# A change to a kernel

A Trainium2 kernel in raw Bass. Each change is traced through the code before it is run; then its result is given, and at the end why.

## The inputs

From the reference program:

~~~python
kernel_name = 'mk_gnn_resnorm_d2_gnn_r8_8b49ae'
~~~

The reference program's inputs, by name, type and shape:

~~~text
x: float32 [12500, 64]
src: int32 [400000]
dst: int32 [400000]
edge_attr_32: float32 [400000, 32]
L0_gnn_W1n: float32 [64, 128]
L0_gnn_b1n: float32 [128]
L0_gnn_W2n: float32 [128, 64]
L0_gnn_b2n: float32 [64]
L0_gnn_W1e: float32 [32, 64]
L0_gnn_b1e: float32 [64]
L0_gnn_W2e: float32 [64, 64]
L0_gnn_b2e: float32 [64]
L0_gnn_res_w: float32 [1]
L0_gnn_dp_scale: float32 [1]
L0_gnn_gamma: float32 [64]
L0_gnn_beta: float32 [64]
L1_gnn_W: float32 [64, 64]
L1_gnn_b: float32 [64]
~~~

## The kernel

This version passes the check below. Parts that the changes do not touch are left out, as marked.

~~~python
import concourse.bass as bass
from concourse import mybir
from contextlib import ExitStack
def gnn_two_layers(nc, x, src, dst, src_t, dst_t, edge_attr, W1n, b1n, W2n, b2n, W1e, b1e, W2e, b2e,
                   res_w, dp_scale, gamma, beta, W, b, out):
    f32, i32, bf16, u8 = mybir.dt.float32, mybir.dt.int32, mybir.dt.bfloat16, mybir.dt.uint8
    ALU, ACT, AX = mybir.AluOpType, mybir.ActivationFunctionType, mybir.AxisListType
    P = 128
    N, D = x.shape
    E, DE = src.shape[0], W1e.shape[0]
    HN = W1n.shape[1]
    EPS = 1e-5
    SLOPE = 0.1
    K = 25
    GE = K * P
    G = E // GE
    assert G * GE == E and HN == P and D == 64 and DE == 32
    B = -(-N // P)
    NL = N - (B - 1) * P
# ... lines 20 to 34 stand in the diff
    IG = 7
    BG = B // IG
    RING = 4
# ... lines 38 to 48 left out
    ctx = ExitStack()
    with ctx:
        def sb(name, shape, dt=f32):
            return ctx.enter_context(nc.sbuf_tensor(name, shape, dt))
        def sem(name):
            return ctx.enter_context(nc.semaphore(name))
        node_rows = nc.dram_tensor("node_rows", [BP * P, D], f32).ap()
        counts = nc.dram_tensor("counts", [RB * P, PITCH], u8).ap()
        hop_parts = nc.dram_tensor("hop_parts", [BP * P, 3 * D], bf16).ap()
# ... lines 58 to 67 stand in the diff
        work = arena[:, TAB_W:TAB_W + WORK_W]
        rows = arena[:, TAB_W + WORK_W:TAB_W + WORK_W + ROWS_W].rearrange("p (q k f) -> p q k f", q=2, k=K)
        dst_i = arena[:, TAB_W + WORK_W + ROWS_W:].bitcast(i32).rearrange("p (g k) -> p g k", k=K)
# ... lines 71 to 76 left out
            .rearrange("p (a b n) -> p a b n", a=RING, n=P)
        U = sb("U", [P, BP, D])
# ... lines 79 to 92 stand in the diff
        weight = sb("weight", [P, T], u8)
        X_flat = X[:, :, :].rearrange("p b f -> p (b f)")
        U_flat = U[:, :, :].rearrange("p b f -> p (b f)")
        left = X_flat[0:8, 0:GE // 2].bitcast(bf16)
        right = X_flat[0:8, GE // 2:GE].bitcast(bf16)
        same = [X_flat[:, GE:GE + K * P // 2].bitcast(bf16).rearrange("p (k e) -> p k e", k=K),
                U_flat[:, 4096:4096 + K * P // 2].bitcast(bf16).rearrange("p (k e) -> p k e", k=K)]
        ZW = COLS // 4
# ... lines 101 to 107 stand in the diff
        ident = sb("ident", [P, P])
        upper_f = sb("upper_f", [P, P])
        ones_b = sb("ones_b", [P, P], bf16)
        zeros_b = sb("zeros_b", [1, 512], bf16)
# ... lines 112 to 125 left out
        w1e = sb("w1e", [P, 2, P])
        w2e = sb("w2e", [P, 2, D])
        b1e_c = sb("b1e_c", [P, 1])
# ... lines 129 to 137 left out
        scale = sb("scale", [P, 1])
# ... lines 139 to 144 left out
        rng_i = sb("rng_i", [P, 2], i32)
        row0 = sb("row0", [P, 1])
        seg_f = sb("seg_f", [P, NS])
        seg_i = sb("seg_i", [1, 2, NS], i32)
        seg_w = sb("seg_w", [1, 2, NS])
        end_i = sb("end_i", [P, K], i32)
# ... lines 151 to 157 stand in the diff
        row_t = tab[:, 0:T].bitcast(i32)
        tile_no = arena[:, TAB_W + WORK_W:TAB_W + WORK_W + T].bitcast(i32)
        whole = work[:, 0:GE].bitcast(i32)
        norms = X_flat[:, 0:GE]
        digit = [H_all[:, :, :].rearrange("p b f -> p (b f)")[:, a * GE // 2:(a + 1) * GE // 2].bitcast(bf16)
                 for a in range(3)]
# ... lines 164 to 170 stand in the diff
        s_const = sem("constants_made")
        s_wzero = sem("weight_tiles_zeroed")
        s_load = sem("weights_loaded")
        s_xld = sem("x_loaded")
        s_ids = sem("indices_loaded")
        s_dg = sem("dst_groups_loaded")
# ... lines 177 to 182 stand in the diff
        s_xTs = sem("x_transpose_copied")
        s_n1 = sem("node_layer1_done")
        s_nb = sem("node_bias_done")
        s_nl = sem("node_leaky_done")
        s_n2 = sem("node_layer2_done")
        s_nc = sem("node_rows_copied")
        s_nst = sem("node_rows_stored")
        s_ea = [sem(f"edge_features_in{q}") for q in range(2)]
        s_idx = [sem(f"src_indices_in{q}") for q in range(2)]
        s_ix6 = [sem(f"dst_indices_in{q}") for q in range(2)]
# ... lines 193 to 198 stand in the diff
        s_gsrc = sem("src_groups_loaded")
# ... lines 200 to 217 left out
        s_same = sem("equal_edges_marked")
        s_eq = sem("counts_of_group_made")
# ... lines 220 to 226 left out
        s_conv = [sem(f"counts_converted{a}") for a in range(RING)]
# ... lines 228 to 231 left out
        s_rows = [[sem(f"rows_gathered{q}_{s}") for s in range(S)] for q in range(2)]
# ... lines 233 to 241 left out
        s_fin = sem("output_made")
# ... lines 243 to 253 stand in the diff
        s_used = [sem(f"visit_marks_used{s}") for s in range(S)]
        s_added = sem("visit_added")
        v2 = Visits("message")
        block = ctx.enter_context(nc.Block())
        def step(g, s):
# ... lines 259 to 268 stand in the diff
            return bank[3 + s % 2]
        def ahead(g, q, s):
# ... lines 271 to 276 stand in the diff
            for i in range(apart):
# ... lines 278 to 286 left out
        def group_before(i, g, q):
            return None if isinstance(g, int) and g == 0 else (g - 1, 1 - q)
# ... lines 289 to 294 left out
        N_LOADS = 21
        dst_flat = dst_i.rearrange("p g k -> p (g k)")
# ... lines 297 to 301 left out
        def nodes(ig):
            return slice(ig * BG, (ig + 1) * BG)
        put_to = counts.rearrange("r c -> (r c)").rearrange("(n a) -> n a", a=1)
# ... lines 305 to 391 stand in the diff
        def stores_to(a, n):
# ... lines 393 to 401 left out
        def _(e):
            e.dma_start(dst_g[0:G, :], dst.rearrange("(g e) -> g e", e=GE)).then_inc(s_dg, 16)
            e.dma_start(src_g[0:G, :], src.rearrange("(g e) -> g e", e=GE)).then_inc(s_gsrc, 16)
# ... lines 405 to 410 left out
                        [:, 0:G]).then_inc(s_mark0, 16)
# ... lines 412 to 419 stand in the diff
                            zero_t.unsqueeze(1).to_broadcast([P, COLS // ZW, ZW])).then_inc(s_fill0, 16)
            def load_pair(i, j, q):
                e.wait_ge(s_xT, pair_through(j - 2))
                slot = ea[:, q, 0, :].rearrange("p (b f) -> p b f", b=2)
                if isinstance(j, int) and j == NP - 1:
                    e.dma_start(slot[:, 0, :], x[(B - 2) * P:(B - 1) * P, :]).then_inc(s_xr[q], 16)
                    e.dma_start(slot[0:NL, 1, :], x[(B - 1) * P:N, :]).then_inc(s_xr[q], 16)
# ... lines 427 to 431 left out
            e.wait_ge(s_nc, pair_through(NP - 1))
            e.dma_start(node_rows.rearrange("(b p) f -> p b f", p=P), U[:, :, :]).then_inc(s_nst, 16)
            def load_group(i, g, q):
                e.wait_ge(s_l1, through(step(g - 2, S - 1)))
                e.dma_start(ea[:, q, :, :].rearrange("p s e -> p (s e)"), edge_attr[bass.ds(g * P, P), :])\
                    .then_inc(s_ea[q], 16)
                if not isinstance(i, int) or i > 0:
                    for s in range(S):
                        e.wait_ge(s_rows[q][s], i * (16 * W_OF[s]))
                        e.sem_inc(s_turn["sync"], 1)
                e.dma_start(idx[:, q, :], src[bass.ds(g * GE, GE)].rearrange("(p k) -> p k", k=K))\
                    .then_inc(s_idx[q], 16)
            def load_digits(g):
                first = e.snap(g * GE)
                e.wait_ge(s_gram, through(step(g - 1, S - 1)))
                e.sem_inc(s_turn["sync"], 1)
# ... lines 448 to 488 left out
            for seg in range(NS + 1):
                for q in range(2):
                    if seg < NS:
                        e.wait_ge(s_put[q], e.value_load(seg_i[0:1, q, seg:seg + 1], min_val=1,
                                                         max_val=16 * K * ((G + 1) // 2)))
                        e.sem_inc(s_turn["sync"], 1)
# ... lines 495 to 508 left out
            e.dma_start(out[(B - 1) * P:N, :], H[0:NL, B - 1, :]).then_inc(s_out, 16)
            e.wait_ge(s_out, 16 * (IG + 1))
        @block.gpsimd
        def _(e):
            e.memset(ident[:, :], 0.0).then_inc(s_fill, 1)
            e.memset(upper_f[:, :], 1.0).then_inc(s_fill, 1)
            e.memset(ones_b[:, :], 1.0).then_inc(s_fill, 1)
# ... lines 516 to 527 stand in the diff
                            base=0, pattern=[[-1, P]], channel_multiplier=1)
            e.affine_select(out=upper_f[:, :], in_=upper_f[:, :], compare_op=ALU.is_gt, fill=0.0,
                            base=0, pattern=[[1, P]], channel_multiplier=-1).then_inc(s_const, 1)
# ... lines 531 to 536 left out
            def gather_nodes(g):
                q = g % 2
                if g >= 2:
                    e.wait_ge(s_msg, through(step(g - 2, S - 1)))
                e.wait_ge(s_idx[q], (g // 2 + 1) * 16)
                for k in range(K):
# ... lines 543 to 545 left out
                    ).then_inc(s_rows[q][k // Q], 16)
            def put_cells(first, last):
                for t in range(first, last):
                    g = t // K
                    q = g % 2
                    if t % K == 0:
                        e.wait_ge(s_eq, g + 3)
# ... lines 553 to 579 left out
        def _(e):
            e.wait_ge(s_wzero, 1)
            loads = [(w1n[0:D, 0, :], W1n), (w1n[D:P, 1, :], W1n), (w2n[:, :], W2n),
                     (b1n_c[:, :], b1n.rearrange("(n a) -> n a", a=1)), (b2n_r[:, :], row_of(b2n, None)),
                     (w2e[0:D, 0, :], W2e), (w2e[D:P, 1, :], W2e), (b2e_f[:, :], row_of(b2e, 3)),
                     (b1e_c[0:D, :], b1e.rearrange("(n a) -> n a", a=1)),
                     (b1e_c[D:P, :], b1e.rearrange("(n a) -> n a", a=1)),
# ... lines 587 to 593 stand in the diff
                e.dma_start(to, of).then_inc(s_load, 16)
            e.sem_inc(s_xTs, 2)
            e.sem_inc(s_nb, 2)
            e.wait_ge(s_load, 16 * N_LOADS)
            def node_copies(i, j, q):
                e.wait_ge(s_xT, pair_through(j))
                e.wait_ge(s_n1, pair_through(j - 2))
                nc.scalar.activation(eaT[:, q, :], bank[0][:, q * P:(q + 1) * P],
                                     ACT.Copy).then_inc(s_xTs, 1)
                e.wait_ge(s_n1, pair_through(j))
                e.wait_ge(s_nl, pair_through(j - 2))
                nc.scalar.activation(hb[:, q, :], bank[1 + q][:, 0:2 * P], ACT.Identity,
                                     bias=b1n_c[:, :]).then_inc(s_nb, 1)
# ... lines 607 to 609 left out
            for h in range(2):
# ... lines 611 to 618 stand in the diff
                w = W_OF[s]
# ... lines 620 to 657 stand in the diff
            for n in range(3):
                deviation(n)
            def convert_counts(h, seg, ig, first, last, places=(1, 3)):
                n0 = loads_before(h, seg, ig)
                with e.Fori(first, last) as n:
                    for a in places:
                        e.wait_ge(s_a[a], (n + (n0 + 1)) * 16)
                        e.wait_ge(s_afree[a], n + (n0 + 1))
                        nc.scalar.activation(ring[:, a, :, :], raw[:, a, :, :], ACT.Copy).then_inc(s_conv[a], 1)
            def store_parts(h, ig):
                e.wait_ge(s_parts, IG * h + ig + 1)
                e.dma_start(hop_rows[:, nodes(ig), :],
                            new_parts[:, ig % 2].rearrange("p b t f -> p b (t f)")).then_inc(s_pst[ig], 16)
# ... lines 671 to 680 left out
            def copy_h2(ig, part):
                n0, n1 = BATCHES[part]
                e.wait_ge(s_hT, 2 * ig + part + 1)
                nc.scalar.activation(eaT[:, 0:n1 - n0, :].rearrange("p a e -> p (a e)"),
                                     last_bank[:, 0:(n1 - n0) * P], ACT.Copy).then_inc(s_hTs, 1)
# ... lines 686 to 701 left out
        def _(e):
# ... lines 703 to 710 left out
            def node_network(i, j, q):
                e.wait_ge(s_xr[q], (i + 1) * 16 if not (isinstance(j, int) and j == NP - 1) else (i + 2) * 16)
                e.wait_ge(s_xTs, pair_through(j - 2))
                nc.tensor.transpose(bank[0][:, q * P:(q + 1) * P],
                                    ea[:, q, 0, :], ident[:, :]).then_inc(s_xT, 1)
                e.wait_ge(s_xTs, pair_through(j))
                e.wait_ge(s_nb, pair_through(j - 2))
                for h in range(2):
                    mm = nc.tensor.matmul(bank[1 + q][:, h * P:(h + 1) * P], w1n[:, h, :],
                                          eaT[:, q, :], start=True, stop=True)
                mm.then_inc(s_n1, 1)
                e.wait_ge(s_nl, pair_through(j))
                e.wait_ge(s_nc, pair_through(j - 2))
                for h in range(2):
                    o = bank[3 + q][:, h * D:(h + 1) * D]
                    nc.tensor.matmul(o, ones_f[:, :], b2n_r[:, :], start=True, stop=False)
                    mm = nc.tensor.matmul(o, hl[:, q, h * P:(h + 1) * P], w2n[:, :], start=False, stop=True)
                mm.then_inc(s_n2, 1)
            over(e, NP, node_network)
            e.wait_ge(s_nc, pair_through(NP - 1))
# ... lines 731 to 737 left out
            nc.tensor.transpose(bank[4][:, P:P + RB], ends_2[:, 0, :], ident[0:RB, 0:RB]).then_inc(s_before, 1)
# ... lines 739 to 745 stand in the diff
                    e.wait_ge(s_f, 32 * (g + 1))
# ... lines 747 to 780 stand in the diff
            e.wait_ge(s_ea[0], 16)
            layer1(0, 0, 0)
            layer1(0, 0, 1)
            def edge_network(i, g, q):
                for s in range(S):
# ... lines 786 to 788 left out
                        layer1(*t)
# ... lines 790 to 800 stand in the diff
                    if before_it:
                        e.wait_ge(s_taken, before_it - len(hop_bank) + j + 1)
                    nc.tensor.matmul(o[:, 0:6 * D], ones_b[0:1, :], zeros_b[:, 0:6 * D], start=True, stop=False)
            def hop(h, seg, ig, first, last):
                r0 = SEGS[h][seg][0]
                n0 = loads_before(h, seg, ig)
                with e.Fori(first, last) as n:
                    for a in range(RING):
                        e.wait_ge(s_conv[a], n + (n0 + 2))
                        moving = hop_in[:, bass.ds(n * RING + (r0 + a), 1), :].rearrange("p a f -> p (a f)")
                        for b in range(BG):
                            o = hop_bank[b // 2][:, b % 2 * 3 * D:(b % 2 + 1) * 3 * D]
                            mm = nc.tensor.matmul(o, ring[:, a, b, :], moving, start=False, stop=False)
                        mm.then_inc(s_afree[a], 1)
# ... lines 815 to 835 left out
            def last_product(ig, part):
                n0, n1 = BATCHES[part]
                e.wait_ge(s_hTs, 2 * ig + part + 1)
                for n in range(n1 - n0):
                    for h in range(2):
                        o = last_bank[:, n * P + h * D:n * P + (h + 1) * D]
                        nc.tensor.matmul(o, ones_f[:, :], b_r[:, :], start=True, stop=False)
                        mm = nc.tensor.matmul(o, eaT[:, n, :], wT[:, h, :], start=False, stop=True)
                mm.then_inc(s_lin, 1)
# ... lines 845 to 866 left out
        def _(e):
            done = [0]
            def link(ins):
# ... lines 870 to 876 stand in the diff
                link(nc.vector.scalar_tensor_tensor(
# ... lines 878 to 884 stand in the diff
            nc.vector.memset(zero_t, 0.0).then_inc(s_zt, 1)
            nc.vector.memset(w1e[:, :, :], 0.0)
# ... lines 887 to 889 left out
            nc.vector.memset(ea[:, :, 0, :], 0.0).then_inc(s_wzero, 1)
            e.wait_ge(s_dg, 16)
# ... lines 892 to 898 stand in the diff
            link(nc.vector.tensor_copy(end_f[0:G, :], end_i[0:G, :]))
            link(nc.vector.tensor_tensor(end_f[0:G, :], end_f[0:G, :], tile_of[0:G, :], ALU.add))
# ... lines 901 to 909 left out
            def node_values(i, j, q):
                e.wait_ge(s_nb, pair_through(j))
                e.wait_ge(s_n2, pair_through(j - 2))
                nc.vector.scalar_tensor_tensor(out=hl[:, q, :], in0=hb[:, q, :], scalar=SLOPE,
                                               in1=hb[:, q, :], op0=ALU.mult, op1=ALU.max).then_inc(s_nl, 1)
                e.wait_ge(s_n2, pair_through(j))
                nc.vector.tensor_copy(U[:, bass.ds(j * 2, 2), :],
                                      bank[3 + q][:, 0:2 * D].rearrange("p (b f) -> p b f", f=D))\
                    .then_inc(s_nc, 1)
# ... lines 919 to 943 left out
            high = tab[0:G, 0:GE].bitcast(i32)
# ... lines 945 to 950 left out
            nc.vector.tensor_reduce(ended[0:RB, :], ends, AX.X, ALU.add).then_inc(s_endtot, 1)
            link(nc.vector.tensor_copy(ends_2[:, 0, :], ends))
            for n in range(7):
                d, now, to = 1 << n, n % 2, 1 - n % 2
# ... lines 955 to 970 left out
            link(nc.vector.tensor_scalar(seg_w[:, :, :], seg_w[:, :, :], float(16 * K), 1.0, ALU.mult, ALU.max))
# ... lines 972 to 978 stand in the diff
            for part in range(3):
                link(nc.vector.tensor_copy(b2e_p[:, part, :], b2e_f[:, :]))
                link(nc.vector.tensor_tensor(b2e_f[:, :], b2e_f[:, :], b2e_p[:, part, :], ALU.subtract))
            link(nc.vector.tensor_scalar(b2e_3[:, :], b2e_p[:, 0, :], ident[0:3, 0:1], None, ALU.mult))
            for part in range(1, 3):
                link(nc.vector.scalar_tensor_tensor(
                    out=b2e_3[:, :], in0=b2e_p[:, part, :], scalar=ident[0:3, part:part + 1],
                    in1=b2e_3[:, :], op0=ALU.mult, op1=ALU.add))
            e.sem_inc(s_b3, 1)
# ... lines 988 to 1025 stand in the diff
            nc.vector.memset(X[:, B - 1, :], 0.0).then_inc(s_xz, 1)
            def spread(t):
# ... lines 1028 to 1039 left out
            e.wait_ge(s_load, 16 * N_LOADS)
            e.wait_ge(s_xld, 32)
            e.wait_ge(s_nst, 16)
            nc.vector.tensor_scalar(var[:, :], agg0[:, :, D], 1.0, None, ALU.add).then_inc(s_var, 1)
# ... lines 1044 to 1195 left out
~~~

## The check

Each version is built for the chip and then run in the instruction-level simulator with its race detector on. The run must end, and the outputs must be finite and agree with the reference within bounds. A version can fail by a data race, a semaphore race, a deadlock, NaN or inf, wrong values, a read of memory that it has not written, or a refusal by the build. The simulator fills memory that was never written with NaN and refuses most reads of bytes that still belong to an earlier tile.

## Change 1, to the kernel above

~~~diff
--- before.py
+++ after.py
@@ -20,15 +20,16 @@
     IDS = 3 * D // 2
     R = IDS + 2
     PW = D + 2
-    Q = 4
+    Q = 8
     S = -(-K // Q)
+    SF = -(-K // 4)
     W_OF = [min(Q, K - Q * s) for s in range(S)]
     BIAS = 2 * S
     BP = B
     NP = B // 2
     T = E // P
     assert B % 2 == 0 and NP % 2 == 1 and T == G * K and B * P <= 1 << 14
-    assert S == 7 and G % 2 == 1 and B < 128
+    assert S == 4 and G % 2 == 1 and B < 128
     RB = -(-(N + T) // (4 * P)) * 4
     PITCH = 1 << 14
     COLS = B * P
@@ -58,10 +59,11 @@
         digits = nc.dram_tensor("digits", [12, E], bf16).ap()
         row_ends = nc.dram_tensor("row_ends", [G * P, 1], f32).ap()
         range_dram = nc.dram_tensor("range_dram", [1, P], i32).ap()
+        place_dram = nc.dram_tensor("place_dram", [1, P], f32).ap()
         X = sb("X", [P, BP, D])
         PARTS_W = 2 * K * 3 * PW // 2
         TAB_W = (B + 1) * (D + 1)
-        WORK_W = 2 * K * D + 2 * S * P
+        WORK_W = GE + 2 * SF * P
         ROWS_W = 2 * K * D
         arena = sb("arena", [P, TAB_W + WORK_W + ROWS_W + T])
         tab = arena[:, 0:TAB_W]
@@ -79,14 +81,17 @@
         H_all = sb("H", [P, B + 1, D])
         H = H_all[:, 0:B, :]
         cell = sb("cell", [P, T], i32)
-        msg = work[:, 0:2 * K * D].rearrange("p (q k f) -> p q k f", q=2, k=K)
-        ea = work[:, 2 * K * D:WORK_W].rearrange("p (q s e) -> p q s e", q=2, s=S)
+        ea = work[:, GE:WORK_W].rearrange("p (q s e) -> p q s e", q=2, s=SF)
         eaT = sb("eaT", [P, 4, P])
         hidden_v = sb("hidden_v", [P, 16 * P])
         hb = hidden_v[:, 0:8 * P].rearrange("p (a e) -> p a e", a=4)
         hl = hidden_v[:, 8 * P:16 * P].rearrange("p (a e) -> p a e", a=4)
-        OH = sb("OH", [P, K, 2 * P], bf16)
-        new_parts = OH[:, :, :].rearrange("p k e -> p (k e)")[:, 0:2 * BG * 3 * D]\
+        hidden_sb = hidden_v[:, 0:8 * P].rearrange("p (a e) -> p a e", a=2)
+        sloped = hidden_v[:, 8 * P:16 * P].rearrange("p (a e) -> p a e", a=2)
+        b1e_slope = sb("b1e_slope", [P, 1])
+        OH_all = sb("OH", [P, K, 2 * P], bf16)
+        OH = OH_all[:, :, 0:P]
+        new_parts = OH_all[:, :, :].rearrange("p k e -> p (k e)")[:, 0:2 * BG * 3 * D]\
             .rearrange("p (q b t f) -> p q b t f", q=2, t=3, f=D)
         group_sums = hidden_v[:, 0:BG * D].rearrange("p (b f) -> p b f", f=D)
         idx = sb("idx", [P, 2, K], i32)
@@ -101,7 +106,16 @@
         zero_t = X_flat[:, GE + K * P // 2:GE + K * P // 2 + ZW // 4].bitcast(u8)
         assert GE + K * P // 2 + ZW // 4 <= (BP - 1) * D and 4096 + K * P // 2 <= BP * D
         iota_n = sb("iota_n", [P, P])
-        iota_2 = sb("iota_2", [P, 2 * P], bf16)
+        iota_b = sb("iota_b", [P, P], bf16)
+        iota_share = sb("iota_share", [P, P], bf16)
+        window = sb("window", [P, P], bf16)
+        first_place = sb("first_place", [P, G])
+        in_first = sb("in_first", [P, G])
+        in_second = sb("in_second", [P, G])
+        place = sb("place", [P, 1])
+        folded = sb("folded", [P, D + 1])
+        first_i = sb("first_i", [P, 1], i32)
+        first_f = sb("first_f", [P, 1])
         local = sb("local", [P, 2, K])
         block0 = sb("block0", [P, B + 1])
         node_id = sb("node_id", [P, BP])
@@ -151,7 +165,7 @@
         end_f = sb("end_f", [P, K])
         node_of_row = sb("node_of_row", [P, RB], i32)
         added = sb("added", [P, 2, 2, D])
-        dst_g = OH[:, :, :].rearrange("p k e -> p (k e)").bitcast(i32)
+        dst_g = OH_all[:, :, :].rearrange("p k e -> p (k e)").bitcast(i32)
         parts_2 = H_all[:, :, :].rearrange("p b f -> p (b f)")[:, 0:PARTS_W].bitcast(bf16)\
             .rearrange("p (q k t f) -> p q k t f", q=2, k=K, t=3)
         src_g = tab[:, GE:2 * GE].bitcast(i32)
@@ -164,7 +178,9 @@
         DIGIT_ROWS = [r for k in range(4) for r in ([6 + k], [2 + k])] + [[0, 10], [1, 11]]
         N_DIGITS = len(DIGIT_ROWS)
         rng_d = sb("rng_d", [1, 1, P], i32)
-        bank = [ctx.enter_context(nc.psum_tensor(f"bank{i}", [P, 512], f32)) for i in range(6)]
+        compared = ctx.enter_context(nc.psum_tensor("compared", [P, 2, 512], f32))
+        bank = [ctx.enter_context(nc.psum_tensor(f"bank{i}", [P, 512], f32)) for i in range(1, 5)]
+        bank = [compared[:, 0, :], *bank, compared[:, 1, :]]
         sums = ctx.enter_context(nc.psum_tensor("sums", [P, 2, 512], f32))
         s_turn = {k: sem(f"{k}_turns") for k in ("sync", "gpsimd", "vector", "scalar")}
         s_fill = sem("fills_landed")
@@ -177,6 +193,9 @@
         s_dv = sem("vector_op_done")
         s_rngd = sem("ranges_made")
         s_rngst = sem("ranges_stored")
+        s_place = sem("first_places_loaded")
+        s_b1 = sem("edge_bias_sloped")
+        s_folded = sem("visit_sums_folded")
         s_rngld = [sem("dst_ranges_loaded")]
         s_xr = [sem(f"x_pair_in{q}") for q in range(2)]
         s_xT = sem("x_transposed")
@@ -193,6 +212,10 @@
         s_l1 = sem("edge_layer1_done")
         s_eb = sem("edge_bias_done")
         s_lk = sem("edge_leaky_done")
+        s_high = sem("high_parts_made")
+        s_rest = sem("rests_made")
+        s_mid = sem("middle_parts_made")
+        s_low = sem("low_parts_made")
         s_l2 = sem("edge_layer2_done")
         s_b3 = sem("edge_bias_parts_made")
         s_msg = sem("messages_made")
@@ -243,11 +266,6 @@
         s_out = sem("output_stored")
         class Visits:
             def __init__(self, tag):
-                self.high = sem(f"{tag}_high_parts_made")
-                self.rest1 = sem(f"{tag}_first_rest_made")
-                self.mid = sem(f"{tag}_middle_parts_made")
-                self.rest2 = sem(f"{tag}_second_rest_made")
-                self.low = sem(f"{tag}_low_parts_made")
                 self.done = sem(f"{tag}_group_summed")
         s_local = sem("visit_local_ids_made")
         s_marks = [sem(f"visit_marks{s}") for s in range(S)]
@@ -259,10 +277,6 @@
             return g * S + s
         def through(n):
             return n + (1 + BIAS)
-        def before(g, s):
-            return step(g, s) - (1 if s == 0 else 2)
-        def before4(g, s):
-            return step(g, s) - (4 if s >= 4 else 7 if s == 3 else 3)
         def hidden(s):
             return bank[1 + s % 2]
         def edge_out(s):
@@ -271,6 +285,8 @@
             if s < S:
                 return g, q, s
             return None if isinstance(g, int) and g == G - 1 else (g + 1, 1 - q, s - S)
+        def messages_of(s):
+            return edge_out(s)[:, 0:W_OF[s] * D].rearrange("p (k f) -> p k f", f=D)
         def tiles(s):
             return slice(Q * s, Q * s + W_OF[s])
         def over(e, count, body, apart=0):
@@ -305,87 +321,76 @@
         def a_block(value):
             return nc.s_assert_within(value, 0, B - 1, skip_runtime_bounds_check_because=
                                       "the ranges hold block numbers of the nodes of edges")
-        def make_high(e, v, g, q, data, parts, signal=True):
-            i = nc.scalar.activation(parts, data, ACT.Copy)
-            if signal:
-                i.then_inc(v.high, 1)
-        def make_rest1(e, v, g, data, parts):
-            e.wait_ge(v.high, g + 3)
-            nc.vector.tensor_tensor(data, data, parts[:, :, 0, 0:D], ALU.subtract).then_inc(v.rest1, 1)
-        def make_mid(e, v, g, data, parts):
-            e.wait_ge(v.rest1, g + 1)
-            nc.scalar.activation(parts[:, :, 1, 0:D], data, ACT.Copy).then_inc(v.mid, 1)
-        def make_rest2(e, v, g, data, parts):
-            e.wait_ge(v.mid, g + 1)
-            nc.vector.tensor_tensor(data, data, parts[:, :, 1, 0:D], ALU.subtract).then_inc(v.rest2, 1)
-        def make_low(e, v, g, data, parts):
-            e.wait_ge(v.rest2, g + 1)
-            nc.scalar.activation(parts[:, :, 2, 0:D], data, ACT.Copy).then_inc(v.low, 1)
         def mark_and_add(e, regs, g, q, which, ids, table, width):
-            seen, last_blk, last_row = regs
+            seen, last_blk, last_row, last_g = regs
             lo, hi = block_range(e, g, which)
-            with e.Fori(lo, hi + 1, 2) as blk:
+            with e.Fori(lo, hi + 1) as blk:
                 n = e.snap(seen)
                 blk = a_block(blk)
                 e.wait_ge(s_marks[S - 1], n + 1)
+                nc.vector.scalar_tensor_tensor(out=window[:, :], in0=iota_b[:, :], scalar=first_place[:, bass.ds(g, 1)],
+                                               in1=iota_share[:, :], op0=ALU.is_lt, op1=ALU.add)
                 nc.vector.tensor_scalar(local[:, q, :], ids[:, bass.ds(g * K, K)],
-                                        block0[:, bass.ds(blk, 1)], None, ALU.subtract)\
+                                        block0[:, bass.ds(blk, 1)], 1.0 / P, ALU.subtract, ALU.mult)\
                     .then_inc(s_local, 1)
-                add_last(e, n, last_blk, last_row, table, width)
+                add_last(e, n, last_blk, last_row, last_g, table, width)
                 e.wait_ge(s_local, n + 1)
                 for s in range(S):
                     e.wait_ge(s_used[s], n + 1)
                     for k in range(Q * s, Q * s + W_OF[s]):
-                        i = nc.vector.tensor_scalar(OH[:, k, :], iota_2[:, :], local[:, q, k:k + 1],
+                        i = nc.vector.tensor_scalar(OH[:, k, :], window[:, :], local[:, q, k:k + 1],
                                                     None, ALU.is_equal)
                     i.then_inc(s_marks[s], 1)
                 e.reg_mov(last_row, q)
                 e.reg_mov(last_blk, blk)
+                e.reg_mov(last_g, g)
                 e.reg_add(seen, seen, 1)
-        def add_last(e, n, last_blk, last_row, table, width):
+        def add_last(e, n, last_blk, last_row, last_g, table, width):
             first = e.snap(last_blk, min_val=0, max_val=B - 1) * width
-            row = sums[:, bass.ds(e.snap(last_row, min_val=0, max_val=1), 1), 0:2 * width]
+            group = e.snap(last_g, min_val=0, max_val=G - 1)
+            row = sums[:, bass.ds(e.snap(last_row, min_val=0, max_val=1), 1), 0:3 * PW]
             e.wait_ge(s_used[S - 1], n + 1)
             e.wait_ge(s_added, n + 1)
-            part = table[:, bass.ds(first, 2 * width)]
-            nc.vector.tensor_tensor(part, part, row.rearrange("p a f -> p (a f)"), ALU.add)\
-                .then_inc(s_added, 1)
-        def sum_by_node(e, v, regs, g, q, which, parts, width):
+            nc.vector.tensor_reduce(folded[:, 0:width], row.rearrange("p a (t f) -> p f (a t)", t=3)[:, 0:width, :],
+                                    AX.X, ALU.add).then_inc(s_folded, 1)
+            e.wait_ge(s_folded, n + 1)
+            for mask, first in ((in_first, first), (in_second, first + width)):
+                part = table[:, bass.ds(first, width)]
+                i = nc.vector.scalar_tensor_tensor(out=part, in0=folded[:, 0:width], scalar=mask[:, bass.ds(group, 1)],
+                                                   in1=part, op0=ALU.mult, op1=ALU.add)
+            i.then_inc(s_added, 1)
+        def sum_by_node(e, v, regs, g, q, which, parts):
             seen, free = regs
             lo, hi = block_range(e, g, which)
             e.reg_add(free, seen, 1)
-            with e.Fori(lo, hi + 1, 2):
+            with e.Fori(lo, hi + 1):
                 n = e.snap(seen)
                 e.wait_ge(s_added, e.snap(free))
-                nc.tensor.matmul(sums[:, q, 0:2 * width], ones_b[0:1, :], zeros_b[:, 0:2 * width],
+                nc.tensor.matmul(sums[:, q, 0:3 * PW], ones_b[0:1, :], zeros_b[:, 0:3 * PW],
                                  start=True, stop=False)
                 for s in range(S):
                     e.wait_ge(s_marks[s], n + 2)
                     for k in range(Q * s, Q * s + W_OF[s]):
-                        for half in range(2):
-                            for t in range(3):
-                                w = width if t == 0 else D
-                                mm = nc.tensor.matmul(sums[:, q, half * width:half * width + w],
-                                                      OH[:, k, half * P:(half + 1) * P],
-                                                      parts[:, k, t, 0:w], start=False, stop=False)
+                        mm = nc.tensor.matmul(sums[:, q, 0:3 * PW], OH[:, k, :],
+                                              parts[:, k, :, :].rearrange("p t f -> p (t f)"),
+                                              start=False, stop=False)
                     if s == S - 1:
-                        mm = nc.tensor.matmul(sums[:, q, 0:2 * width], ones_b[0:1, :],
-                                              zeros_b[:, 0:2 * width], start=False, stop=True)
+                        mm = nc.tensor.matmul(sums[:, q, 0:3 * PW], ones_b[0:1, :],
+                                              zeros_b[:, 0:3 * PW], start=False, stop=True)
                     mm.then_inc(s_used[s], 1)
                 e.reg_add(seen, seen, 1)
                 e.reg_add(free, seen, 2)
-            nc.tensor.matmul(bank[0][0:1, 511:512], ones_b[0:1, 0:1],
-                             zeros_b[:, 0:1], start=True, stop=True).then_inc(v.done, 1)
+            e.wait_ge(s_used[S - 1], e.snap(seen) + 1)
+            e.sem_inc(v.done, 1)
         def first_row(e, regs):
             e.reg_mov(regs[1], 0)
             e.reg_mov(regs[2], 1)
-        def open_sums(e, regs, width):
+            e.reg_mov(regs[3], 0)
+        def open_sums(e):
             for s in range(S - 1):
                 e.sem_inc(s_used[s], 1)
-            nc.tensor.matmul(sums[:, 1, 0:2 * width], ones_b[0:1, :], zeros_b[:, 0:2 * width],
+            nc.tensor.matmul(sums[:, 1, 0:3 * PW], ones_b[0:1, :], zeros_b[:, 0:3 * PW],
                              start=True, stop=True).then_inc(s_used[S - 1], 1)
-            if regs is not None:
-                e.reg_add(regs[0], regs[0], 1)
         def loads_before(h, seg, ig):
             lengths = [(r1 - r0) // RING for r0, r1 in SEGS[h]]
             return h * IG * RB // RING + IG * sum(lengths[:seg]) + ig * lengths[seg]
@@ -412,8 +417,11 @@
             e.wait_ge(s_rngd, 1)
             e.dma_start(range_dram[0:1, 0:G].rearrange("a g -> g a"), rng_i[0:G, 0:1])\
                 .then_inc(s_rngst, 16)
-            e.wait_ge(s_rngst, 16)
+            e.dma_start(place_dram[0:1, 0:G].rearrange("a g -> g a"), first_f[0:G, 0:1])\
+                .then_inc(s_rngst, 16)
+            e.wait_ge(s_rngst, 32)
             e.dma_start(rng_d[0:1, 0, 0:G], range_dram[0:1, 0:G]).then_inc(s_rngld[0], 16)
+            e.dma_start(first_place[:, :], place_dram[0:1, 0:G].to_broadcast([P, G])).then_inc(s_place, 16)
             e.wait_ge(s_zt, 1)
             def zero_counts(n):
                 e.dma_start(counts[bass.ds(n * P, P), 0:COLS].rearrange("p (n z) -> p n z", z=ZW),
@@ -516,12 +524,13 @@
             e.memset(zeros_b[:, :], 0.0)
             e.memset(ones_ff[:, :], 1.0).then_inc(s_fill, 1)
             small = dict(channel_multiplier=0, allow_small_or_imprecise_dtypes=True)
-            e.iota(iota_2[:, :], [[1, 2 * P]], base=0, **small)
+            e.iota(iota_b[:, :], [[1, P]], base=0, **small)
             e.iota(block0[:, :], [[P, B + 1]], base=0, **small)
             lanes = dict(allow_small_or_imprecise_dtypes=True)
             e.iota(tile_of[:, :], [[1, K]], base=0, channel_multiplier=K, **lanes)
             e.iota(tile_first[:, :], [[0, 1]], base=0, channel_multiplier=K, **lanes)
             e.iota(row_no[:, :], [[1, P]], base=0, channel_multiplier=P, **lanes)
+            e.iota(place[:, :], [[0, 1]], base=0, channel_multiplier=1, **lanes)
             e.iota(tile_no, [[1, T]], base=0, channel_multiplier=0)
             e.wait_ge(s_fill, 4)
             e.affine_select(out=ident[:, :], in_=ident[:, :], compare_op=ALU.not_equal, fill=1.0,
@@ -587,7 +596,7 @@
                      (w_sb[:, 0, :], W), (w_sb[:, 1, :], W), (b_r[:, :], row_of(b, None)),
                      (gam[:, :], row_of(gamma, P)), (bet[:, :], row_of(beta, P)),
                      (scl[:, 0:1], row_of(dp_scale, P)), (scl[:, 1:2], row_of(res_w, P))]
-            for t in range(Q):
+            for t in range(P // DE):
                 loads.append((w1e[DE * t:DE * (t + 1), t // 2, D * (t % 2):D * (t % 2) + D], W1e))
             assert len(loads) == N_LOADS
             for to, of in loads:
@@ -611,8 +620,8 @@
                 last = nc.scalar.activation(wT[h * D:(h + 1) * D, h, :], bank[3][h * D:(h + 1) * D, 0:D],
                                             ACT.Copy)
             last.then_inc(s_wTs, 1)
-            e.sem_inc(s_eb, BIAS)
-            e.sem_inc(s_same, BIAS)
+            for s_of in (s_eb, s_same, s_high, s_mid):
+                e.sem_inc(s_of, BIAS)
             for a in (1, 3):
                 e.sem_inc(s_conv[a], 1)
             def mark_same(g, q, s):
@@ -620,38 +629,36 @@
                 e.wait_ge(s_gram, through(step(g, s)))
                 if s == 0:
                     e.wait_ge(s_eq, g + 1)
-                nc.scalar.activation(same[q][:, tiles(s), :],
-                                     bank[5][:, 0:w * P].rearrange("p (k e) -> p k e", e=P),
+                nc.scalar.activation(same[q][:, tiles(s), :].rearrange("p k e -> p (k e)"),
+                                     compared[:, :, :].rearrange("p a e -> p (a e)")[:, 0:w * P],
                                      ACT.Relu, bias=one, scale=-1.0).then_inc(s_same, 1)
-            def add_bias(g, s):
-                parts, cols = (P, 2 * P) if W_OF[s] == Q else (D, P)
+            def make_slope(g, s):
+                parts, cols = (P, 4 * P) if W_OF[s] == Q else (D, P)
                 e.wait_ge(s_l1, through(step(g, s)))
-                e.wait_ge(s_lk, through(before4(g, s)))
-                nc.scalar.activation(hb[0:parts, s % 4, 0:cols], hidden(s)[0:parts, 0:cols],
-                                     ACT.Identity, bias=b1e_c[0:parts, :]).then_inc(s_eb, 1)
-            add_bias(0, 0)
-            add_bias(0, 1)
-            def high_of_step(g, q, s):
+                e.wait_ge(s_lk, through(step(g, s) - 2))
+                nc.scalar.activation(sloped[0:parts, s % 2, 0:cols], hidden(s)[0:parts, 0:cols], ACT.Identity,
+                                     bias=b1e_slope[0:parts, :], scale=SLOPE).then_inc(s_eb, 1)
+            def make_high(g, q, s):
                 e.wait_ge(s_msg, through(step(g, s)))
-                make_high(e, v2, g, q, msg[:, q, tiles(s), 0:D], parts_2[:, q, tiles(s), 0, 0:D],
-                          signal=(s == S - 1))
-            e.sem_inc(v2.high, 2)
-            e.sem_inc(v2.low, 2)
+                if s == 0:
+                    e.wait_ge(v2.done, g + 1)
+                nc.scalar.activation(parts_2[:, q, tiles(s), 0, 0:D], messages_of(s), ACT.Copy).then_inc(s_high, 1)
+            def make_mid(g, q, s):
+                e.wait_ge(s_rest, through(step(g, s)))
+                nc.scalar.activation(parts_2[:, q, tiles(s), 1, 0:D], messages_of(s), ACT.Copy).then_inc(s_mid, 1)
+            e.wait_ge(s_b1, 1)
+            make_slope(0, 0)
+            make_slope(0, 1)
             def edge_copies(i, g, q):
-                for s in range(S):
-                    if (t := ahead(g, q, s + 2)) is not None:
-                        add_bias(t[0], t[2])
-                    if s == 1:
-                        e.wait_ge(v2.done, g + 1)
-                    if s > 0:
-                        high_of_step(g, q, s - 1)
-                    if s == 3 and (t := group_before(i, g, q)) is not None:
-                        make_low(e, v2, t[0], msg[:, t[1], :, 0:D], parts_2[:, t[1]])
-                    mark_same(g, q, s)
-                high_of_step(g, q, S - 1)
-                make_mid(e, v2, g, msg[:, q, :, 0:D], parts_2[:, q])
+                for s in (0, 2):
+                    for n in (s, s + 1):
+                        if (t := ahead(g, q, n + 2)) is not None:
+                            make_slope(t[0], t[2])
+                        make_high(g, q, n)
+                        mark_same(g, q, n)
+                    make_mid(g, q, s)
+                    make_mid(g, q, s + 1)
             over_groups(e, edge_copies, apart=1)
-            make_low(e, v2, G - 1, msg[:, 0, :, 0:D], parts_2[:, 0])
             def deviation(n):
                 e.wait_ge(s_var, n + 1)
                 nc.scalar.activation(std[:, :], var[:, :], ACT.Sqrt).then_inc(s_dev, 1)
@@ -739,7 +746,7 @@
             e.wait_ge(s_segs, 1)
             e.wait_ge(s_rngld[0], 16)
             e.wait_ge(s_wTs, 1)
-            open_sums(e, None, D + 1)
+            open_sums(e)
             def compare_edges(g, s):
                 w = W_OF[s]
                 if s == 0:
@@ -747,34 +754,37 @@
                 e.wait_ge(s_same, through(step(g, s) - 1))
                 for k in range(w):
                     edges = slice((Q * s + k) * P, (Q * s + k + 1) * P)
-                    mm = nc.tensor.matmul(bank[5][:, k * P:(k + 1) * P], left[:, edges], right[:, edges],
+                    mm = nc.tensor.matmul(compared[:, k // 4, k % 4 * P:(k % 4 + 1) * P], left[:, edges], right[:, edges],
                                           start=True, stop=True)
                 mm.then_inc(s_gram, 1)
             def layer1(g, q, s):
-                e.wait_ge(s_eb, through(before(g, s)))
+                e.wait_ge(s_lk, through(step(g, s) - 2))
                 o = hidden(s)
                 if W_OF[s] == Q:
                     for h in range(2):
-                        mm = nc.tensor.matmul(o[:, h * P:(h + 1) * P], w1e[:, h, :], ea[:, q, s, :],
+                        mm = nc.tensor.matmul(o[:, h * 2 * P:(h + 1) * 2 * P], w1e[:, h, :],
+                                              ea[:, q, 2 * s:2 * s + 2, :].rearrange("p s e -> p (s e)"),
                                               start=True, stop=True)
                 else:
-                    mm = nc.tensor.matmul(o[0:D, 0:P], w1e[0:DE, 0, 0:D], ea[0:DE, q, s, :],
+                    mm = nc.tensor.matmul(o[0:D, 0:P], w1e[0:DE, 0, 0:D], ea[0:DE, q, 2 * s, :],
                                           start=True, stop=True)
                 mm.then_inc(s_l1, 1)
             def layer2(g, s):
                 w = W_OF[s]
                 e.wait_ge(s_lk, through(step(g, s)))
-                e.wait_ge(s_msg, through(before(g, s)))
+                e.wait_ge(s_low, through(step(g, s) - 2))
                 o = edge_out(s)
                 nc.tensor.matmul(o[:, 0:w * D], ones_b[0:3, :],
                                  b2e_3[:, :].unsqueeze(1).to_broadcast([3, w, D]), start=True, stop=False)
                 if w == Q:
-                    for h in range(2):
-                        mm = nc.tensor.matmul(o[:, h * P:(h + 1) * P], hl[:, s % 4, h * P:(h + 1) * P],
-                                              w2e[:, :, :].rearrange("p t f -> p (t f)"),
-                                              start=False, stop=(h == 1))
+                    for four in range(2):
+                        for h in range(2):
+                            to, of = (4 * four + 2 * h) * D, (2 * h + four) * P
+                            mm = nc.tensor.matmul(o[:, to:to + 2 * D], hidden_sb[:, s % 2, of:of + P],
+                                                  w2e[:, :, :].rearrange("p t f -> p (t f)"),
+                                                  start=False, stop=(four + h == 2))
                 else:
-                    mm = nc.tensor.matmul(o[:, 0:D], hl[0:D, s % 4, 0:P], w2e[0:D, 0, :],
+                    mm = nc.tensor.matmul(o[:, 0:D], hidden_sb[0:D, s % 2, 0:P], w2e[0:D, 0, :],
                                           start=False, stop=True)
                 mm.then_inc(s_l2, 1)
             e.wait_ge(s_b3, 1)
@@ -790,11 +800,11 @@
                     layer2(g, s)
                     compare_edges(g, s)
                 if (t := group_before(i, g, q)) is not None:
-                    e.wait_ge(v2.low, t[0] + 3)
-                    sum_by_node(e, v2, regs, *t, 0, parts_2[:, t[1]], D + 1)
+                    e.wait_ge(s_low, through(step(t[0], S - 1)))
+                    sum_by_node(e, v2, regs, *t, 0, parts_2[:, t[1]])
             over_groups(e, edge_network, apart=1)
-            e.wait_ge(v2.low, G - 1 + 3)
-            sum_by_node(e, v2, regs, G - 1, 0, 0, parts_2[:, 0], D + 1)
+            e.wait_ge(s_low, through(step(G - 1, S - 1)))
+            sum_by_node(e, v2, regs, G - 1, 0, 0, parts_2[:, 0])
             def open_banks(h, seg, ig):
                 before_it = len(hop_bank) * rounds_before(h, seg, ig)
                 for j, o in enumerate(hop_bank):
@@ -870,7 +880,7 @@
                 done[0] += 1
                 ins.then_inc(s_dv, 1)
                 e.wait_ge(s_dv, done[0])
-            regs = [e.alloc_register(f"dve_{name}") for name in ("seen", "blk", "row")]
+            regs = [e.alloc_register(f"dve_{name}") for name in ("seen", "blk", "row", "group")]
             e.reg_mov(regs[0], 0)
             first_row(e, regs)
             def pack_ranges(low_high):
@@ -878,7 +888,7 @@
                     out=rng_f[0:G, 0:1], in0=low_high[0:G, 1:2], scalar=256.0, in1=low_high[0:G, 0:1],
                     op0=ALU.mult, op1=ALU.add))
                 nc.vector.tensor_copy(rng_i[0:G, 0:1], rng_f[0:G, 0:1]).then_inc(s_rngd, 1)
-            for s_of, n in ((s_nl, 2), (s_nc, 2), (s_lk, BIAS), (s_msg, BIAS), (s_eq, 2), *((s_conv[a], 1) for a in (0, 2))):
+            for s_of, n in ((s_nl, 2), (s_nc, 2), (s_lk, BIAS), (s_rest, BIAS), (s_low, BIAS), (s_msg, BIAS), (s_eq, 2), *((s_conv[a], 1) for a in (0, 2))):
                 e.sem_inc(s_of, n)
             for counter in (s_added, *s_marks):
                 e.sem_inc(counter, 1)
@@ -892,7 +902,11 @@
             link(nc.vector.tensor_reduce(rng_f[0:G, 0:1], dst_g[0:G, :], AX.X, ALU.min))
             link(nc.vector.tensor_reduce(rng_f[0:G, 1:2], dst_g[0:G, :], AX.X, ALU.max))
             link(nc.vector.tensor_copy(rng_i[0:G, :], rng_f[0:G, :]))
+            link(nc.vector.tensor_scalar(first_i[0:G, :], rng_i[0:G, 0:1], P - 1, None, ALU.bitwise_and))
+            link(nc.vector.tensor_copy(first_f[0:G, :], first_i[0:G, :]))
+            link(nc.vector.tensor_tensor(rng_i[0:G, 1:2], rng_i[0:G, 1:2], rng_i[0:G, 0:1], ALU.subtract))
             link(nc.vector.tensor_scalar(rng_i[0:G, :], rng_i[0:G, :], 7, None, ALU.arith_shift_right))
+            link(nc.vector.tensor_tensor(rng_i[0:G, 1:2], rng_i[0:G, 1:2], rng_i[0:G, 0:1], ALU.add))
             pack_ranges(rng_i)
             e.wait_ge(s_const, 1)
             e.wait_ge(s_ends, 16)
@@ -972,7 +986,14 @@
             nc.vector.tensor_copy(seg_i[:, :, :], seg_w[:, :, :]).then_inc(s_segs, 1)
             for a in range(3):
                 e.wait_ge(s_digst[a], 16 * stores_to(a, N_DIGITS))
-            nc.vector.memset(parts_2[:, :, :, 0, D:PW], 1.0)
+            link(nc.vector.memset(parts_2[:, :, :, :, D:PW], 0.0))
+            nc.vector.memset(parts_2[:, :, :, 0, D:D + 1], 1.0)
+            e.wait_ge(s_load, 16 * N_LOADS)
+            nc.vector.tensor_scalar(b1e_slope[:, :], b1e_c[:, :], SLOPE, None, ALU.mult).then_inc(s_b1, 1)
+            e.wait_ge(s_place, 16)
+            link(nc.vector.tensor_scalar(iota_share[:, :], iota_b[:, :], 1.0 / P, None, ALU.mult))
+            link(nc.vector.tensor_scalar(in_first[:, :], first_place[:, :], place[:, 0:1], None, ALU.is_le))
+            link(nc.vector.tensor_scalar(in_second[:, :], in_first[:, :], -1.0, 1.0, ALU.mult, ALU.add))
             nc.vector.memset(left, 1.0).then_inc(s_lr, 1)
             nc.vector.memset(right, 1.0).then_inc(s_lr, 1)
             e.wait_ge(s_load, 16 * N_LOADS)
@@ -988,38 +1009,46 @@
             e.wait_ge(s_ids, 16)
             e.wait_ge(s_rngld[0], 16)
             def leaky(g, s):
-                parts, cols = (P, 2 * P) if W_OF[s] == Q else (D, P)
+                parts, cols = (P, 4 * P) if W_OF[s] == Q else (D, P)
                 e.wait_ge(s_eb, through(step(g, s)))
-                e.wait_ge(s_l2, through(before4(g, s)))
+                e.wait_ge(s_l2, through(step(g, s) - 2))
                 nc.vector.scalar_tensor_tensor(
-                    out=hl[0:parts, s % 4, 0:cols], in0=hb[0:parts, s % 4, 0:cols], scalar=SLOPE,
-                    in1=hb[0:parts, s % 4, 0:cols], op0=ALU.mult, op1=ALU.max).then_inc(s_lk, 1)
+                    out=hidden_sb[0:parts, s % 2, 0:cols], in0=hidden(s)[0:parts, 0:cols], scalar=b1e_c[0:parts, :],
+                    in1=sloped[0:parts, s % 2, 0:cols], op0=ALU.add, op1=ALU.max).then_inc(s_lk, 1)
             leaky(0, 0)
+            leaky(0, 1)
+            def message(i, g, q, s):
+                w = W_OF[s]
+                e.wait_ge(s_l2, through(step(g, s)))
+                e.wait_ge(s_rows[q][s], (i + 1) * (16 * w))
+                nc.vector.tensor_tensor(messages_of(s), messages_of(s), rows[:, q, tiles(s), :], ALU.mult)\
+                    .then_inc(s_msg, 1)
+            def make_rest(g, q, s):
+                e.wait_ge(s_high, through(step(g, s)))
+                nc.vector.tensor_tensor(messages_of(s), messages_of(s), parts_2[:, q, tiles(s), 0, 0:D], ALU.subtract)\
+                    .then_inc(s_rest, 1)
+            def make_low(g, q, s):
+                e.wait_ge(s_mid, through(step(g, s)))
+                nc.vector.tensor_tensor(parts_2[:, q, tiles(s), 2, 0:D], messages_of(s), parts_2[:, q, tiles(s), 1, 0:D],
+                                        ALU.subtract).then_inc(s_low, 1)
             def messages(i, g, q):
-                def message(s):
-                    w = W_OF[s]
-                    e.wait_ge(s_l2, through(step(g, s)))
-                    e.wait_ge(s_rows[q][s], (i + 1) * (16 * w))
-                    nc.vector.tensor_tensor(msg[:, q, tiles(s), 0:D],
-                                            edge_out(s)[:, 0:w * D].rearrange("p (k f) -> p k f", f=D),
-                                            rows[:, q, tiles(s), :], ALU.mult).then_inc(s_msg, 1)
-                e.wait_ge(v2.low, g + 1)
-                for s in range(S):
-                    if (t := ahead(g, q, s + 1)) is not None:
-                        leaky(t[0], t[2])
-                    if s > 0:
-                        message(s - 1)
-                message(S - 1)
-                make_rest1(e, v2, g, msg[:, q, :, 0:D], parts_2[:, q])
+                for s in (0, 2):
+                    for n in (s, s + 1):
+                        message(i, g, q, n)
+                        if (t := ahead(g, q, n + 2)) is not None:
+                            leaky(t[0], t[2])
+                    make_rest(g, q, s)
+                    make_rest(g, q, s + 1)
+                    make_low(g, q, s)
+                    make_low(g, q, s + 1)
                 if (t := group_before(i, g, q)) is not None:
                     mark_and_add(e, regs, *t, 0, dst_flat, tab, D + 1)
-                make_rest2(e, v2, g, msg[:, q, :, 0:D], parts_2[:, q])
                 e.wait_ge(s_same, through(step(g, S - 1)))
                 with nc.allow_low_precision(reason="a count of at most 128 is exact in a byte"):
                     nc.vector.tensor_reduce(weight[:, bass.ds(g * K, K)], same[q], AX.X, ALU.add).then_inc(s_eq, 1)
             over_groups(e, messages, apart=1)
             mark_and_add(e, regs, G - 1, 0, 0, dst_flat, tab, D + 1)
-            add_last(e, e.snap(regs[0]), regs[1], regs[2], tab, D + 1)
+            add_last(e, e.snap(regs[0]), regs[1], regs[2], regs[3], tab, D + 1)
             e.wait_ge(s_added, e.snap(regs[0]) + 2)
             wide = [P, B, D]
             e.wait_ge(s_eq, G + 2)
~~~

### Trace

1. The hunks in order.
   - Q 4→8, so S = 4, W_OF = [8,8,8,1], BIAS = 8. SF = 7 now sizes `ea`.
   - `place_dram` is added, and WORK_W = GE + 2·SF·P.
   - `msg` is dropped. `hidden_sb` and `sloped` alias `hb` and `hl`. OH becomes the first 128 columns of `OH_all`.
   - `iota_2` becomes `iota_b`, `iota_share` and `window`, with masks, `folded` and `first_i/f`.
   - `compared` holds two PSUM banks, aliased as bank[0] and bank[5].
   - New semaphores: s_place, s_b1, s_folded, s_high, s_rest, s_mid, s_low. The per-Visits ones except `done` are dropped.
   - Block visits step by 1 with a shifted window; `add_last` folds three parts and adds twice with masks; `sum_by_node` issues one matmul per k.
   - The sync engine moves first places. Scalar, tensor and vector run the split on messages held in PSUM.

2. Sizes. WORK_W was 2·25·64 + 2·7·128 = 4992 and is 3200 + 1792 = 4992, so the arena is unchanged. PSUM is 2 + 4 + 2 = 8 banks, exactly the eight per partition that the Trainium skill states on its PSUM page. SBUF grows by the small tiles, about 0.8 KiB plus 12·G bytes; the total cannot be formed because allocations are left out. `for t in range(P // DE)` is still four loads, so N_LOADS = 21 holds.

3. Layer 1. For s=0 each h writes 256 columns at 0 or 256 of bank[1] from `ea[:, q, 0:2]`; s=2 uses slices 4:6; s=3 uses slice 6 of 7 on 32 rows. Is the bank free? `layer1` waits `s_lk` of step−2. `leaky`, the last reader of hidden(s), itself waits s_eb, so both the scalar and vector reads are over. With S even, parity carries across groups.

4. Leaky. Scalar makes 0.1·x + 0.1·b; vector takes max(x+b, that). Input x is the only PSUM tensor, b1e_c is a pointer scalar, and `sloped` is in SBUF. `b1e_slope` is written before s_b1, which scalar awaits. WAR: `sloped` is guarded by s_lk step−2, `hidden_sb` by s_l2 step−2. Could the first write to `sloped` hit `hl` still read by the node network? `make_slope(0,0)` waits s_l1, set by a tensor instruction after all node matmuls, and those complete in order. It closes.

5. Layer 2. The bias matmul with start covers w·64 = 512 columns; then (four,h) writes `(4·four+2·h)·64` = 0, 128, 256, 384, from hidden columns (2h+four)·128. That matches layer 1's layout h·256 + four·128. `stop` is true only at (1,1). One group per bank, so no clearing of another group's bits.

6. Messages in PSUM. For step s: PE l2 → DVE `message` in place → ACT high → DVE rest in place → ACT mid → DVE low. Each link waits: s_l2, s_msg, s_high, s_rest, s_mid; the next layer2 on the bank waits s_low step−2. Steps s and s+1 use bank[3] and bank[4]. No two engines meet in a bank. Every DVE op has one PSUM input; PSUM outputs are fp32, and bf16 goes only to `parts_2` in SBUF.

7. Does the new order deadlock? Group 0, all biased sems at 8. PE: layer1(2) needs lk(0) = 9, done before the loop; layer2(0), compare(0). ACT: slope(2), high(0), same(0), slope(3), high(1), same(1), mid(0), mid(1). DVE: message(0), leaky(2), message(1), leaky(3), rest(0), rest(1), low(0), low(1). PE at s=1 needs lk(1) and low(−1), both met. layer1(group 1, 0) at s=2 needs lk(2), met. layer2(2) needs low(0), which needs mid(0), which ACT issues before anything of step 2. compare(2) comes after layer2(2) and ACT waits for it only after the mids. No cycle appears; lines between, such as the s_ea wait, are left out.

8. Parts reuse. High of step 0 waits `v2.done` ≥ g+1, the same count as the old code. PE now waits `s_used[S - 1]` ≥ seen+1 (initial 1 from open_sums plus one per visit) before incrementing. So done follows completed matmuls. At the end of group g−1, sums of g−2 and DVE's marks of g−2 pair up before group g's high is needed.

9. Visit counts. Visit 0: DVE waits s_marks[3] ≥ 1 (initial 1), writes window and local, s_local = 1; add_last waits s_used[3] ≥ 1 and s_added ≥ 1, folds zeroed sums[:,1], s_folded = 1, s_added = 2. PE waits s_added ≥ n+1 first in a group, then n+2 within it. First in a group, visit n needs visit n−2 added, which is add_last(n−1), count n+1. Neighbouring groups use different rows, each its own bank, so DVE's read and PE's write do not collide. Final add_last waits seen+1, and the end waits s_added seen+2, the value it gives.

10. Window arithmetic. With first = min & 127, window blk covers [128·blk+first, +128). `hi` = ((max−min)>>7) + lo gives exactly the needed number with step 1. Window values e/128 or 1+e/128 need at most 8 significant bits (255/128), exact in bf16; local is (id−block0)/128 in fp32, also exact. in_first is place ≥ first, its complement goes to blk+1; blk+1 ≤ B fits tab's B+1 blocks.

11. Does `folded` read unwritten or junk columns? Columns D:PW of all three parts are zeroed (linked), then column D of part 0 set to 1.0; matmuls write all 198 columns. The reduce takes f = 0..64, so the count column is 1+0+0. The `folded` rewrite waits s_added of the previous visit.

12. first_place. first_i is taken from rng_i before the shift, first_f is linked ahead of s_rngd; two stores raise s_rngst to 32, awaited in full before both reads; DVE awaits s_place = 16 before the masks. `place` and `iota_b` precede s_const on gpsimd. Each is written before its first read.

13. Compare. k//4 puts four 128-column products in each bank; ACT reads w·128 contiguous columns across the two banks after s_gram, and the next compare waits s_same. The old done-matmul into bank[0] is removed, so nothing else touches it in this phase. `same[q]` reuse waits s_eq g+1: 2 + (g−1) reductions, i.e. through group g−2, as required.

14. Weighing. No certain fault was met. The riskiest new access is the in-place PSUM split shared by three engines, closed by `e.wait_ge(s_low, through(step(g, s) - 2))` and the sem chain in step 6. Residual risk is SBUF space and leftover uses in unprinted lines. The forecast is a pass.

Verdict before the run: it passes the check (chance of passing: 77 in 100).

### Result

The version passed the check. It also gave the right result on a Trainium2 chip.

## Why change 1 passed

A near version deadlocked:

~~~text
DeadlockException: Deadlock detected!
simulate(): machine quiescent with 9 timeline(s) still parked — deadlock:
  Core 0: DVE waits for PE, PE waits for ACT, ACT waits for DVE.
  The program has branches, so an instruction said to be still to come may never run.
  Core 0: DVE is stuck at I-35507 (EventSemaphore, just before kernel.py:350): visit_marks_used3 (Sem228) is 79 and must be >= 80. PE I-25141 (Matmult, kernel.py:374) adds 1 on each pass of its loop, and PE is stuck in that loop at I-25239; 3 more instructions would add to it.
[cut]
~~~

From that version to this one (the hunks that bear on the fault; 11 others are left out):

~~~diff
--- before.py
+++ after.py
@@ -1018,12 +1034,14 @@
             def messages(i, g, q):
                 for s in (0, 2):
-                    message(i, g, q, s)
-                    message(i, g, q, s + 1)
+                    for n in (s, s + 1):
+                        message(i, g, q, n)
+                        if (t := ahead(g, q, n + 2)) is not None:
+                            leaky(t[0], t[2])
                     make_rest(g, q, s)
                     make_rest(g, q, s + 1)
                     make_low(g, q, s)
                     make_low(g, q, s + 1)
-                    if s == 0 and (t := group_before(i, g, q)) is not None:
-                        mark_and_add(e, regs, *t, 0, dst_flat, tab, D + 1)
+                if (t := group_before(i, g, q)) is not None:
+                    mark_and_add(e, regs, *t, 0, dst_flat, tab, D + 1)
                 e.wait_ge(s_same, through(step(g, S - 1)))
                 with nc.allow_low_precision(reason="a count of at most 128 is exact in a byte"):
~~~

The easiest place to break was the point at which DVE marks the previous group. PE issues `sum_by_node` only after its loop over a group's steps, and `compare_edges` there waits `e.wait_ge(s_same, through(step(g, s) - 1))`. ACT's `mark_same` of step 2 follows `make_high`, which waits for step 2's `s_msg` from DVE.

The near version ran `mark_and_add` under `if s == 0`, before the messages of steps 2 and 3. DVE then waited for `visit_marks_used3`, 79 against 80. With 1 from `open_sums`, 79 means 78 finished visits; the wait for 80 is likely that of a group's second visit, since a group's first needs only earlier groups' sums. PE could not begin those sums: compare of step 3 needs `s_same` of step 2, which needs the withheld message. This matches DVE waits for PE, PE for ACT, ACT for DVE. That PE's stuck instruction is that compare is likely; its wait is not printed.

Here `mark_and_add` stands after the whole `for s in (0, 2):` loop. All four messages and lows are issued first, so ACT finishes `s_same`, PE passes compare of step 3 and reaches the sums. The later `s_same` wait on DVE needs only compares that PE issues before the sums. The rule, from code and message: an engine must issue what its partner needs before waiting on that partner.

The trace in hindsight. Step 7 was nearest to the deciding matter, but it ran only group 0, where `group_before` gives nothing and `mark_and_add` is not reached. Its words "before anything of step 2" are also too wide, because its own list puts `slope(2)` ahead of `mid(0)`; this does no harm, since that slope waits only for `s_l1` of step 2 and `s_lk` of step 0. Step 8 said the marks and sums "pair up" without tracing compare of step 3 or a group's second visit, so the real risk was closed only in part.

Step 2 is false in "about 0.8 KiB": declared widths give 532 bytes net per partition (256 for the three bf16 tiles less `iota_2`, 260 for `folded`, 16 for four one-column tiles), plus 12·G, before padding.

Step 7 left the `s_ea` lines open, and step 8 rests on an initial `v2.done` count that is not printed. The pass settles the space and simulator-order doubts; the right result on the chip is separate evidence.

To carry over. When a block that hands work back and forth with another engine moves inside a software-pipelined loop, trace a middle group with two visits and check that everything the partner must pass first is issued before the first wait on it.
